# A change to a kernel

A Trainium2 kernel in raw Bass. Each change is traced through the code before it is run; then its result is given, and at the end why.

## The inputs

From the reference program:

~~~python
kernel_name = 'mk_seq_postln_d1_jaxref_r8_3449e5'
~~~

The reference program's inputs, by name, type and shape:

~~~text
L0_attn_x: float32 [2, 1024, 256]
L0_attn_Wq: float32 [256, 256]
L0_attn_Wk: float32 [256, 64]
L0_attn_Wv: float32 [256, 64]
L0_attn_Wo: float32 [256, 256]
L0_ffn_router_w: float32 [8, 256]
L0_ffn_gate_up_proj: float32 [8, 256, 1024]
L0_ffn_down_proj: float32 [8, 512, 256]
L0_ffn_shared_gate_w: float32 [256, 512]
L0_ffn_shared_up_w: float32 [256, 512]
L0_ffn_shared_down_w: float32 [512, 256]
~~~

## The kernel

This version passes the check below. Parts that the changes do not touch are left out, as marked.

~~~python
import concourse.bass as bass
from concourse import mybir
from contextlib import ExitStack
F32 = mybir.dt.float32
BF16 = mybir.dt.bfloat16
I32 = mybir.dt.int32
ALU = mybir.AluOpType
ACT = mybir.ActivationFunctionType
AX = mybir.AxisListType
P = 128
B, T, C = 2, 1024, 256
NTOK = B * T
NH, NG, D = 16, 4, 16
HG = NH // NG
NU = B * NG
E, H, I = 8, 256, 512
KC = C // P
NT = NTOK // P
CH = 512
NCH = NTOK // CH
TPC = CH // P
# ... lines 22 to 28 left out
TH0 = ROW0 + D * len(Q_PART)
# ... lines 30 to 33 left out
SCALE = float(D) ** -0.5
# ... lines 35 to 37 left out
VW = D + 1
VP = 32
# ... lines 40 to 46 left out
def row_max_tiles():
    tiles = []
    for qi in range(NQ):
        w = min(qi + 1, 4) * P
        heads = [[0, 1, 2, 3]] if qi == 0 else [[0, 1], [2], [3]] if qi == 1 else [[h] for h in range(HG)]
        tiles += [(qi, hs[0], len(hs), 0, w, False) for hs in heads]
        if qi >= 4:
            w = (qi - 3) * P
            per = max(1, 4 * P // w) if w != 3 * P else 1
            tiles += [(qi, h, per, 4 * P, w, True) for h in range(0, HG, per)]
    return tiles
def prob_group(s):
    tiles = []
    for j in range(4):
        if s <= j:
            tiles.append((j, 0, j, s, s == 0, s == j))
        else:
            qi, i, at = NQ - 1 - j, s - j - 1, NQ - 2 - 2 * j
            kb = i if i < at else qi if i == at else i - 1
            tiles.append((j, 1, qi, kb, i == 0, s == GROUPS - 1))
    return sorted(tiles, key=lambda tile: tile[2] != tile[3])
def first_tiles(n):
    lots, i = len(JOBS) - FIRST_A, n - FIRST_A
    return range(i * (NA - 1) // lots, (i + 1) * (NA - 1) // lots)
JOBS = [(c, k) for c in (0, 1) for k in (0, 2)] + [(0, 1), (1, 1)] + [(c, k) for c in (2, 3) for k in (0, 2)] + [
    (2, 1), (3, 1)]
NJ = len(JOBS)
DIRECT = 4
FIRST_A, ACT_CASTS = 4, 6
Q_AT, K_AT = (0, (3, 5), 4), (2, (0, 5), 1)
A_TILES = row_max_tiles()
NA = len(A_TILES) + 1
HALF_A = min(t for t, tile in enumerate(A_TILES) if tile[0] >= NQ // 2)
GROUPS = 9
SB = 3
LEAD, AHEAD = 3, 15
# ... lines 83 to 89 stand in the diff
        return u * NA + NA - 1 if last else (u + 1) * NA + LEAD - 1
    if isinstance(u, int) and u == 0:
        return t
    return u * NA + (t - 1 if t < LEAD else t)
def max_stream(u):
    own = [(u, t) for t in range(NA - 1)]
    if u == 0:
        return own
    return own[:LEAD] + [(u - 1, NA - 1)] + own[LEAD:] + ([(u, NA - 1)] if u == NU - 1 else [])
def layer(nc, x_d, xT_d, wq_d, wk_d, wv_d, wo_d, rt_d, gu_d, dn_d, sg_d, su_d, sd_d, cf_d, cb_d, al_d, one_d, zero_d, thq_d, thk_d,
          out_d):
    with ExitStack() as ctx:
        def sb(name, shape, dt=F32):
            return ctx.enter_context(nc.sbuf_tensor(name, shape, dt))
        def sem(name):
# ... lines 105 to 111 stand in the diff
        ps = ctx.enter_context(nc.psum_tensor("ps", [P, 8, 512], F32))
        wgu = sb("wgu", [P, E * KC * 2 * I])
        qk_or_dn = sb("qk_or_dn", [P, E * FC * H])
        qk16 = qk_or_dn[:, :].bitcast(BF16)
        Q6 = [qk16[:, i * HG * T:(i + 1) * HG * T].rearrange("p (h t) -> p h t", h=HG) for i in range(STEP)]
        k_at = STEP * HG * T
        K6 = [qk16[:, k_at + i * T:k_at + (i + 1) * T] for i in range(STEP)]
        wdn = qk_or_dn
        wsg = sb("wsg", [P, KC, I])
        wsu = sb("wsu", [P, KC, I])
        wsd = sb("wsd", [P, FC, H])
        x_all = sb("x_all", [P, NT, C])
        probs = sb("probs", [P, 3 * 4, 512])
        pr2 = probs[:, :, :].rearrange("p a b -> p (a b)")
        xTc = pr2[:, 0:NCH * KC * CH].rearrange("p (c k t) -> p c k t", c=NCH, k=KC)
        x1T = [qk_or_dn[:, 2 * KC * T:3 * KC * T].rearrange("p (k t) -> p k t", k=KC),
               pr2[:, 0:KC * T].rearrange("p (k t) -> p k t", k=KC)]
        rows = sb("rows", [P, NT, C + 1])
        V_all = sb("V_all", [P, NU, NQ, VW])
        Vs = sb("Vs", [P, STEP, NQ, VP])
        yU = sb("yU", [P, 2, 512])
        wq = yU[:, 0, :].rearrange("p (k n) -> p k n", k=KC)
        wkv = yU[:, 1, 0:KC * P].rearrange("p (k n) -> p k n", k=KC)
        wo = sb("wo", [P, KC, C])
        rt = sb("rt", [P, KC, E])
# ... lines 137 to 144 left out
        vT = tmp[NG * D:P, 3840:3840 + CH]
        rest0 = [tmp[:, 2304 + r * CH:2304 + (r + 1) * CH] for r in range(3)]
        yTc = [tmp[:, i * 1024:(i + 1) * 1024].rearrange("p (k t) -> p k t", k=KC) for i in range(3)]
        rdc = [tmp[0:NH, 3072 + i * CH:3072 + (i + 1) * CH] for i in range(2)]
        den = tmp[:, 4096:4096 + 256]
# ... lines 150 to 156 left out
        xsT = [tmp[:, 3584 + i * 256:3584 + (i + 1) * 256].rearrange("p (k t) -> p k t", k=KC) for i in range(2)]
        z = [rows[:, i, 0:C] for i in range(NZ)]
        mx0 = sb("mx0", [P, HG, NQ])
        mx1 = sb("mx1", [P, HG, 4])
        mrest = sb("mrest", [P, HG * NQ])
        mparts = sb("mparts", [P, 3, HG * NQ], BF16)
        mrow = sb("mrow", [3 * HG * NQ, P], BF16)
# ... lines 164 to 183 left out
        after = sb("after", [P, MT, E])
# ... lines 185 to 191 left out
        sel = cf[0:NH, CF_SEL:CF_SEL + P]
# ... lines 193 to 206 left out
        ones = cb[:, CB_ONE:CB_ONE + P]
        s_wq, s_w0, s_x, s_wo, s_wsh, s_wgu, s_wdn = (
            sem(n) for n in ("s_wq", "s_w0", "s_x", "s_wo", "s_wsh", "s_wgu", "s_wdn"))
        s_xT = [sem(f"s_xT{i}") for i in range(NCH)]
        s_prj, s_ph, s_pr, s_pm, s_pl, s_vT, s_vps, s_vev = (
            sem(n) for n in ("s_prj", "s_ph", "s_pr", "s_pm", "s_pl", "s_vT", "s_vps", "s_vev"))
        s_pw = sem("s_pw")
        s_copies, s_kw = sem("s_copies"), sem("s_kw")
        s_dir = [[sem(f"s_dir{i}{c}") for c in range(2)] for i in range(2)]
        s_one, s_seen = [sem(f"s_one{i}") for i in range(STEP)], sem("s_seen")
        s_qk = [sem(f"s_qk{i}") for i in range(STEP)]
        s_vinit, s_vs = sem("s_vinit"), sem("s_vs")
        s_aps, s_amax, s_split, s_mparts, s_mrow = (
            sem(n) for n in ("s_aps", "s_amax", "s_split", "s_mparts", "s_mrow"))
        s_st, s_exp, s_mask, s_pv, s_yev = (sem(n) for n in ("s_st", "s_exp", "s_mask", "s_pv", "s_yev"))
        s_yst = [sem(f"s_yst{i}") for i in range(2)]
        s_den, s_rd, s_rds = sem("s_den"), sem("s_rd"), sem("s_rds")
        s_ch = [sem(f"s_ch{i}") for i in range(NCH)]
        s_rb, s_yn, s_op, s_res, s_bn, s_rstd, s_x1, s_tp, s_x1T, s_lg = (
            sem(n) for n in ("s_rb", "s_yn", "s_op", "s_res", "s_bn", "s_rstd", "s_x1", "s_tp", "s_x1T", "s_lg"))
        s_half = sem("s_half")
        s_zero, s_zf = sem("s_zero"), sem("s_zf")
        s_rt, s_oh, s_rank, s_ez, s_score, s_slot, s_xsc = (
            sem(n) for n in ("s_rt", "s_oh", "s_rank", "s_ez", "s_score", "s_slot", "s_xsc"))
        s_sc = sem("s_sc")
        s_g, s_u, s_sg, s_h, s_dn, s_acc = (sem(n) for n in ("s_g", "s_u", "s_sg", "s_h", "s_dn", "s_acc"))
        s_xs = [sem(f"s_xs{i}") for i in range(2)]
        s_et, s_ete, s_eg, s_eu, s_es, s_eh, s_eht, s_ehe, s_ed = (
            sem(n) for n in ("s_et", "s_ete", "s_eg", "s_eu", "s_es", "s_eh", "s_eht", "s_ehe", "s_ed"))
        s_accd, s_tok = (sem(n) for n in ("s_accd", "s_tok"))
        s_zin = [sem(f"s_zin{i}") for i in range(NZ)]
        s_z, s_zst, s_zmv, s_zrs, s_fin = (sem(n) for n in ("s_z", "s_zst", "s_zmv", "s_zrs", "s_fin"))
        s_out = [sem(f"s_out{i}") for i in range(NZ)]
# ... lines 240 to 242 left out
        def a_bank(u, t):
            if u == 0 and t < NA - 1:
                return t % 3
            return (0, 1, 7)[max_index(u, t, u == NU - 1) % 3]
        block = ctx.enter_context(nc.Block())
        @block.sync
        def _(sp):
            def wait_for(sem, value):
                sp.wait_ge(sem, value)
# ... lines 252 to 254 left out
                load_unit_q(u, i)
                load_unit_k(u, i)
            def load_unit_head(u, i):
                sp.dma_start(Q6[i][0:M_ROWS, :, :].rearrange("p h t -> p (h t)"), zero_d).then_inc(s_qk[i], 16)
                sp.dma_start(K6[i][M_ROWS:ROW0, :], al_d[bass.ds(u * AL_ROWS, AL_ROWS), :]).then_inc(s_qk[i], 16)
            def load_unit_q(u, i):
                for s, part in enumerate(Q_PART):
                    r = ROW0 + s * D
                    sp.dma_start(Q6[i][r:r + D, :, :], qparts_d[part, bass.ds(u * HG * D, HG * D), :]
                                 .rearrange("(h d) t -> d h t", h=HG)).then_inc(s_qk[i], 16)
            def load_unit_k(u, i):
                for s, n in K_RUNS:
                    r = ROW0 + s * D
# ... lines 268 to 274 stand in the diff
                n = HG * NQ
                for p in range(3):
# ... lines 277 to 299 stand in the diff
                if more:
# ... lines 301 to 306 stand in the diff
            def load_rows(i):
                sp.dma_start(Q6[i][M_ROWS:ROW0, :, :].rearrange("p h t -> p (h t)"), one_d).then_inc(s_one[i], 16)
                sp.dma_start(K6[i][0:M_ROWS, :], one_d[0:M_ROWS, 0:T]).then_inc(s_one[i], 16)
                sp.dma_start(Q6[i][TH0:KROWS, :, :].rearrange("p h t -> p (h t)"), thq_d).then_inc(s_one[i], 16)
                sp.dma_start(K6[i][TH0:KROWS, :], thk_d).then_inc(s_one[i], 16)
            def direct_q(i, c):
                n = JOBS.index((c, 0))
                if i == 0:
                    sp.wait_ge(s_copies, n + 1)
                    sp.wait_ge(s_pl, n + 1)
                for h in range(HG):
                    r = (i * HG + h) * D
                    sp.dma_start(Q6[i][ROW0:TH0, h, c * CH:(c + 1) * CH],
                                 wide[n][r:r + D, :, :].rearrange("p s t -> p (s t)")).then_inc(s_dir[i][c], 16)
            def direct_k(i, c):
# ... lines 322 to 325 left out
                sp.dma_start(K6[i][ROW0:TH0, c * CH:(c + 1) * CH],
                             wide[n][i * D:(i + 1) * D, :, :].rearrange("p s t -> p (s t)")).then_inc(s_dir[i][c], 16)
            def store_k(c):
                n, r = JOBS.index((c, 2)), slice(2 * D, 4 * D)
# ... lines 330 to 337 left out
            sp.dma_start(wkv[:, :, 0:NG * D], wk_d.rearrange("(k p) n -> p k n", p=P)).then_inc(s_w0, 16)
            sp.dma_start(wkv[:, :, NG * D:P], wv_d.rearrange("(k p) n -> p k n", p=P)).then_inc(s_w0, 16)
# ... lines 340 to 355 left out
            load_rows(2)
            for n in range(DIRECT, NJ):
                sp.wait_ge(s_pl, n + 1)
                c, k = JOBS[n]
                b, col = c // 2, (c % 2) * CH
                if k < 2:
                    r, m, dst = b * NH * D + k * P, P, qparts_d
                else:
                    r, m, dst = b * NG * D, NG * D, kparts_d
                sp.dma_start(dst[:, r:r + m, col:col + CH].rearrange("a r t -> r a t"),
                             parts0[n][0:m, :, :]).then_inc(s_pw, 16)
            max_rows(0, 0)
            sp.wait_ge(s_kw, 64)
# ... lines 369 to 393 stand in the diff
                sp.dma_start(wdn[:, e * FC * H:(e + 1) * FC * H].rearrange("p (f n) -> p f n", f=FC),
                             dn_d[e].rearrange("(f p) n -> p f n", p=P)).then_inc(s_wdn, 16)
            def load_tile(j, k):
                sp.dma_start(xs[k], xs_d[bass.ds(j * P, P), :]).then_inc(s_xs[k], 16)
            acc_t = acc_d[0:NTOK, :].rearrange("(n p) c -> p n c", p=P)
            for c in range(NCH):
                v = slice(c * TPC, (c + 1) * TPC)
                if c == NCH - 1:
                    sp.wait_ge(s_sc, 16 * NT)
                    load_tile(0, 0)
                    load_tile(1, 1)
                sp.wait_ge(s_acc, TPC * (c + 1))
# ... lines 406 to 410 left out
            sp.wait_ge(s_accd, 16 * NCH)
# ... lines 412 to 414 left out
        def _(pe):
            pe.wait_ge(s_wq, 16)
            def job(n):
# ... lines 418 to 423 left out
                for kc in range(KC):
                    w = wq[:, kc, k * P:(k + 1) * P] if k < 2 else wkv[:, kc, :]
                    mm = pe.matmul(ps[:, 4 + n % 4, :], w, xTc[:, c, kc, :], start=kc == 0, stop=kc == KC - 1)
                mm.then_inc(s_prj, 1)
            def values(c):
# ... lines 429 to 431 left out
                for t in range(TPC):
                    mm = pe.transpose(ps[:, 3, t * NG * D:(t + 1) * NG * D], vT[:, t * P:(t + 1) * P],
                                      cf[NG * D:P, CF_ID + NG * D:CF_ID + P])
                mm.then_inc(s_vps, 1)
            def max_tile(u, k, t):
                bank = a_bank(u, t)
                i = max_index(u, t, u == NU - 1)
                if i >= 3:
                    pe.wait_ge(s_amax, i - 2)
                if t == NA - 1:
                    pe.wait_ge(s_mparts, u + 1)
                    pe.transpose(ps[0:3 * HG * NQ, bank, 0:P // 2].bitcast(BF16),
# ... lines 444 to 447 left out
                for i in range(nh):
                    q = Q6[k][0:KROWS, h0 + i, qi * P:(qi + 1) * P]
                    o = ps[:, bank, i * w:(i + 1) * w]
# ... lines 451 to 455 left out
            def score(u, s, p):
                k, i = u % STEP, u * (4 * GROUPS) + 4 * s + p
# ... lines 458 to 465 left out
            def weigh(u, s):
                pe.wait_ge(s_exp, u * (4 * GROUPS) + 4 * s + 4 + SB)
                if s <= 1:
                    pe.wait_ge(s_yev, u * 2 + s + 1)
                if s < GROUPS - 1:
                    pe.wait_ge(s_mask, u * (GROUPS - 1) + s + 1)
                for p, (j, bank, _, kb, begins, ends) in enumerate(prob_group(s)):
                    mm = pe.matmul(ps[32 * j:32 * j + VP, 2 + bank, :], Vs[:, u % STEP, kb, :],
                                   probs[:, 4 * (s % 3) + p, :], start=begins, stop=ends, skip_group_check=True)
                mm.then_inc(s_pv, 1)
            def some(todo, n):
                for v, t in todo[:n]:
                    if t == 0 and v < STEP:
                        pe.wait_ge(s_one[v], 64)
                    if t == 0 and v < 2:
                        for c in range(2):
                            pe.wait_ge(s_dir[v][c], 16 * (HG + 1))
# ... lines 483 to 486 left out
            def step(u):
                todo = max_stream(u + 1)[AHEAD:] if u + 1 < NU else []
                if u + 2 < NU:
                    todo += max_stream(u + 2)[:AHEAD]
                for s in range(1, GROUPS + 1):
                    at = 0
                    for c in ORDER[s - 1]:
                        if c == "M":
                            some(todo, 1)
                        elif c == "W":
                            weigh(u, s - 1)
                        elif s < GROUPS or u + 1 < NU:
                            score(u + s // GROUPS, s % GROUPS, at)
                            at += 1
                assert not todo
            def first_max(n):
                for t in first_tiles(n):
                    if t in (0, HALF_A):
                        pe.wait_ge(s_dir[0][t // HALF_A], 16 * (HG + 1))
                    max_tile(0, 0, t)
            for n in range(NJ):
                if n == 1:
                    pe.wait_ge(s_w0, 16 * 4)
                job(n)
                if n and JOBS[n - 1][1] == 2:
                    values(JOBS[n - 1][0])
                if n == FIRST_A + 1:
                    pe.wait_ge(s_one[0], 64)
                    pe.wait_ge(s_qk[0], qk_count(0))
                if n > FIRST_A:
                    first_max(n - 1)
            first_max(NJ - 1)
            some(max_stream(1)[:AHEAD], AHEAD)
# ... lines 520 to 526 stand in the diff
            def project(n):
                c, t = n // TPC, n % TPC
                at = TPC - 1 - t if c % 2 else t
                if t == 0:
                    pe.wait_ge(s_yn, c + 1)
                if n == NT // 2:
                    pe.wait_ge(s_rt, 1)
                if n >= 2:
                    pe.wait_ge(s_res, n - 1)
                for kc in range(KC):
                    mm = pe.matmul(ps[:, project_bank(n), 0:C], yTc[c % 3][:, kc, at * P:(at + 1) * P], wo[:, kc, :],
                                   start=kc == 0, stop=kc == KC - 1)
# ... lines 539 to 545 stand in the diff
                        mm = pe.transpose(ps[:, turn_bank[c][kc], t * P:(t + 1) * P],
                                          x_all[:, c * TPC + t, kc * P:(kc + 1) * P], idf)
                    mm.then_inc(s_tp, 1)
            def logits(c):
                pe.wait_ge(s_x1T, KC * (c + 1 if c < 2 else NCH))
                for t in range(TPC):
                    at = (c % 2) * TPC + t
                    for kc in range(KC):
                        mm = pe.matmul(ps[:, logit_bank[c // 2], at * E:(at + 1) * E],
                                       x1T[c // 2][:, kc, at * P:(at + 1) * P], rt[:, kc, :],
# ... lines 556 to 562 stand in the diff
                    for c in LAST_ORDER[s - 1]:
                        if c == "S":
                            score(u, s, at)
                            at += 1
                        elif c == "W":
                            weigh(u, s - 1)
                        elif c == "R":
                            spread(spreads)
                            spreads += 1
                        elif c == "P":
# ... lines 573 to 579 stand in the diff
                step(u)
            last_step()
            def gate_up(n):
                c, f = n // FC, n % FC
                if n == 0:
                    pe.wait_ge(s_exp, SB + NU * 4 * GROUPS)
                if n == 1:
                    pe.wait_ge(s_yev, 2 * NU + 2)
                if n >= 2:
                    pe.wait_ge(s_h, n - 1)
                for w, bank, done in ((wsg, 0, s_g), (wsu, 1, s_u)):
                    for kc in range(KC):
                        mm = pe.matmul(ps[:, gate_bank(n) + bank, :], w[:, kc, f * P:(f + 1) * P],
                                       x1T_part(c)[:, kc, :], start=kc == 0, stop=kc == KC - 1)
                    mm.then_inc(done, 1)
            def down(c):
                pe.wait_ge(s_h, FC * (c + 1))
                for t in range(TPC):
                    n = c * TPC + t
                    if n == 0:
                        pe.wait_ge(s_res, NT)
# ... lines 601 to 606 left out
            def rows_T(j):
# ... lines 608 to 611 left out
                for kc in range(KC):
                    mm = pe.transpose(ps[:, 6, kc * P:(kc + 1) * P], xs[k][:, kc * P:(kc + 1) * P], idf)
                mm.then_inc(s_et, 1)
            def rank():
                pe.wait_ge(s_oh, 2)
                flat = oh16[:, :, :].rearrange("p n e -> p (n e)")
                pe.matmul(ps[:, 7, 0:NT * E], tri, flat, start=True, stop=False, skip_group_check=True)
                for n in range(NT - 1):
                    later = ps[:, 7, (n + 1) * E:NT * E].rearrange("p (n e) -> p n e", e=E)
                    pe.matmul(later, ones, oh16[:, n:n + 1, :].broadcast_to([P, NT - 1 - n, E]), start=False,
                              stop=n == NT - 2, skip_group_check=True)
                for n in range(NT):
                    mm = pe.matmul(ps[:, 6, 256:256 + E], ones, oh16[:, n, :], start=n == 0, stop=n == NT - 1)
# ... lines 625 to 641 stand in the diff
            logits(2)
            logits(3)
            gate_up(6)
            rank()
            gate_up(7)
            for c in range(1, NCH):
                if c + 1 < NCH:
                    gate_up(FC * (c + 1))
                    gate_up(FC * (c + 1) + 1)
                else:
                    pe.wait_ge(s_slot, 1)
                    rows_T(0)
                    rows_T(1)
                down(c)
                if c + 1 < NCH:
# ... lines 657 to 659 left out
            def expert_up(j):
# ... lines 661 to 665 left out
                for half_i, done in ((0, s_eg), (1, s_eu)):
                    for kc in range(KC):
                        mm = pe.matmul(ps[:, 2 * (1 - k) + half_i, :], xsT[k][:, kc, :],
                                       wgu[:, bass.ds(e * (KC * 2 * I) + (kc * 2 * I + half_i * I), I)],
                                       start=kc == 0, stop=kc == KC - 1)
# ... lines 671 to 679 left out
            def expert_down(j):
# ... lines 681 to 683 left out
                for f in range(FC):
                    mm = pe.matmul(ps[:, 7, 0:H], ehT[j % 2][:, f, :],
                                   wdn[:, bass.ds(experts[j] * (FC * H) + f * H, H)],
# ... lines 687 to 700 left out
        def _(act):
            def put_values(c):
                act.wait_ge(s_vps, c + 1)
                b = c // 2
                for t in range(TPC):
                    kb = (c % 2) * TPC + t
                    ins = act.activation(V_all[:, b * NG:(b + 1) * NG, kb, 0:D],
                                         ps[:, 3, t * NG * D:(t + 1) * NG * D].rearrange("p (g d) -> p g d", g=NG),
                                         ACT.Copy)
                ins.then_inc(s_vev, 1)
            for n in range(NJ):
                c, k = JOBS[n]
                m = P if k < 2 else NG * D
# ... lines 714 to 723 left out
                if k == 2:
                    if c >= 1:
                        act.wait_ge(s_vps, c)
                    act.activation(vT, ps[NG * D:P, 4 + n % 4, :], ACT.Copy).then_inc(s_vT, 1)
# ... lines 728 to 730 left out
                    act.wait_ge(s_pr, n + 1)
                    act.activation(parts0[n][0:m, 1, :], rest0[n % 3][0:m, :], ACT.Copy).then_inc(s_pm, 1)
            def weights(u, s):
                for p in range(4):
                    act.wait_ge(s_st, u * (4 * GROUPS) + 4 * s + p + 1)
                    if p == 0:
                        act.wait_ge(s_pv, u * GROUPS + s + 1)
                    act.activation(probs[:, 4 * (s % 3) + p, :], ps[:, 4 + (4 * s + p) % SB, :], ACT.Exp, scale=SCALE
                                   ).then_inc(s_exp, 1)
            def copy_turned(c):
                for kc in range(KC):
                    act.wait_ge(s_tp, KC * c + kc + 1)
                    act.activation(x1T_part(c)[:, kc, :], ps[:, turn_bank[c][kc], :], ACT.Copy).then_inc(s_x1T, 1)
# ... lines 744 to 756 stand in the diff
                act.activation(yU[:, 1, :], ps[:, 3, :], ACT.Copy).then_inc(s_yev, 1)
            weights(0, 0)
            for u in range(NU):
                step(u, last=u == NU - 1)
            def odds(b):
                v = slice(b * NT // 2, (b + 1) * NT // 2)
                act.wait_ge(s_rt, ROUTE_OPS * b + 2)
                act.activation(score[:, v], top[:, v], ACT.Exp, scale=-1.0).then_inc(s_ez, 1)
            for n in range(NCH * FC):
                act.wait_ge(s_g, n + 1)
                if n >= 2:
                    act.wait_ge(s_h, n - 1)
                if n == 4:
                    copy_turned(2)
# ... lines 771 to 778 stand in the diff
                k = j % 2
                act.wait_ge(s_et, j + 1)
                if j >= 2:
                    act.wait_ge(s_eu, j - 1)
                act.activation(xsT[k].rearrange("p k t -> p (k t)"), ps[:, 6, 0:C], ACT.Copy).then_inc(s_ete, 1)
                act.activation(tok[:, j:j + 1], xs[k][:, C:C + 1], ACT.Copy).then_inc(s_tok, 1)
            def silu(j):
                k = j % 2
                act.wait_ge(s_eg, j + 1)
                if j >= 2:
                    act.wait_ge(s_eh, j - 1)
                act.activation(esG[k], ps[:, 2 * (1 - k), :], ACT.Silu).then_inc(s_es, 1)
            def hidden_T(j):
# ... lines 792 to 806 left out
        def _(dve):
# ... lines 808 to 813 left out
            for n in range(NJ):
                m = P if JOBS[n][1] < 2 else NG * D
# ... lines 816 to 833 left out
            dve.wait_ge(s_vev, NCH)
# ... lines 835 to 837 left out
            dve.memset(credit[:, 3:4], 0.0).then_inc(s_yst[0], 16)
            dve.memset(credit[:, 4:5], 0.0).then_inc(s_yst[1], 16)
            def split_max(u):
                dve.wait_ge(s_amax, max_index(u, NA - 2) + 1)
                dve.tensor_tensor(mx0[:, :, 4:NQ], mx0[:, :, 4:NQ], mx1[:], ALU.max).then_inc(s_split, 1)
                dve.wait_ge(s_split, u * 4 + 1)
                m = mx0[:, :, :].rearrange("p h q -> p (h q)")
                dve.tensor_scalar(mparts[:, 0, :], m, -1.0, None, ALU.mult).then_inc(s_split, 1)
                dve.wait_ge(s_split, u * 4 + 2)
                dve.scalar_tensor_tensor(mrest[:], m, -1.0, mparts[:, 0, :], ALU.mult, ALU.subtract
                                         ).then_inc(s_split, 1)
                dve.wait_ge(s_split, u * 4 + 3)
                dve.tensor_copy(mparts[:, 1, :], mrest[:]).then_inc(s_split, 1)
                dve.wait_ge(s_split, u * 4 + 4)
                dve.tensor_tensor(mparts[:, 2, :], mrest[:], mparts[:, 1, :], ALU.subtract).then_inc(s_mparts, 1)
            def turned_max(u):
                dve.wait_ge(s_aps, max_index(u, NA - 1, u == NU - 1) + 1)
                if u > 0:
# ... lines 856 to 864 stand in the diff
                    if t == NA - 1:
                        turned_max(v)
                    else:
# ... lines 868 to 887 stand in the diff
            def scale_rows(c):
                dve.wait_ge(s_rstd, c + 1)
                for n in range(c * TPC, (c + 1) * TPC):
                    ins = dve.tensor_scalar(x_all[:, n, :], x_all[:, n, :], mv[:, n, 0:1], rstd[:, n:n + 1],
                                            ALU.subtract, ALU.mult)
                ins.then_inc(s_x1, 1)
            count = [0]
            def chain(ins):
                count[0] += 1
                ins.then_inc(s_rt, 1)
                dve.wait_ge(s_rt, count[0])
            def choose(b):
                v = slice(b * NT // 2, (b + 1) * NT // 2)
# ... lines 901 to 913 left out
            def confidence(b):
                v = slice(b * NT // 2, (b + 1) * NT // 2)
                dve.wait_ge(s_ez, b + 1)
                chain(dve.tensor_scalar(score[:, v], score[:, v], 1.0, None, ALU.add))
                dve.reciprocal(score[:, v], score[:, v]).then_inc(s_score, 1)
            def hidden(n):
# ... lines 920 to 922 left out
                if f == 0 and c >= 2:
                    dve.wait_ge(s_dn, TPC * (c - 1))
                elif f >= 1 and c >= 1:
                    dve.wait_ge(s_dn, TPC * c)
                dve.tensor_tensor(hidden_part(c, f), sG[n % 2], ps[:, gate_bank(n) + 1, :], ALU.mult).then_inc(s_h, 1)
            def accumulate(c):
                for n in range(c * TPC, (c + 1) * TPC):
# ... lines 930 to 943 left out
                chain(dve.tensor_scalar(start[:], start[:], float(P), None, ALU.mult))
                chain(dve.tensor_tensor(place[:], ps[:, 7, 0:NT * E].rearrange("p (n e) -> p n e", e=E),
                                        start[:, :].rearrange("p (o e) -> p o e", o=1).broadcast_to([P, NT, E]), ALU.add))
                chain(dve.tensor_tensor(place[:], place[:], oh[:], ALU.mult))
                chain(dve.tensor_reduce(slotf[:], place[:], AX.X, ALU.add))
                chain(dve.tensor_copy(slot[:], slotf[:]))
                chain(dve.tensor_tensor(after[:], cf[:, CF_J:CF_J + MT].rearrange("p (j o) -> p j o", o=1)
                                        .broadcast_to([P, MT, E]),
                                        end[:, :].rearrange("p (o e) -> p o e", o=1).broadcast_to([P, MT, E]), ALU.is_ge))
                chain(dve.tensor_reduce(etf[:], after[:], AX.X, ALU.add))
                chain(dve.tensor_scalar(etf[:], etf[:], float(E - 1), None, ALU.min))
                dve.tensor_copy(et[:], etf[:]).then_inc(s_slot, 1)
# ... lines 956 to 977 stand in the diff
            hidden(5)
            choose(1)
            confidence(1)
            hidden(6)
            slots()
            hidden(7)
            for c in range(1, NCH):
                if c + 1 < NCH:
                    hidden(FC * (c + 1))
                accumulate(c)
                if c + 1 < NCH:
                    for f in range(1, FC):
# ... lines 990 to 1020 left out
        def _(pool):
            pool.memset(V_all[:, :, :, D:VW], 1.0).then_inc(s_vinit, 1)
            pool.memset(Vs[:], 0.0).then_inc(s_vinit, 1)
            pool.memset(rows[:, :, 0:C], 0.0).then_inc(s_zero, 1)
            for i in range(NZ):
                pool.memset(rows[:, i::NZ, C:C + 1], float(NTOK + i)).then_inc(s_zero, 1)
            pool.memset(half[:], -0.5).then_inc(s_half, 1)
            for n in range(NJ):
                m = P if JOBS[n][1] < 2 else NG * D
# ... lines 1030 to 1037 left out
            pool.wait_ge(s_vev, NCH)
            def values(u, k):
                pool.tensor_copy(Vs[:, k, :, 0:VW], V_all[:, bass.ds(u, 1), :, :].rearrange("p o n d -> p (o n) d")
# ... lines 1041 to 1043 left out
            def load_gate_up(e):
                pool.dma_start(wgu[:, e * KC * 2 * I:(e + 1) * KC * 2 * I].rearrange("p (k n) -> p k n", k=KC),
# ... lines 1046 to 1058 left out
            def zero_slots():
                pool.wait_ge(s_zero, 1 + NZ)
                xs_t = xs_d.rearrange("(n p) c -> p n c", p=P)
                pool.dma_start(xs_t[:, 0:NT, :], rows[:]).then_inc(s_zf, 16)
                pool.dma_start(xs_t[:, NT:MT, :], rows[:, 0:MT - NT, :]).then_inc(s_zf, 16)
                pool.dma_start(acc_d[NTOK:NTOK + NZ, :], rows[0:NZ, 0, 0:C]).then_inc(s_zf, 16)
            zero = pool.to_reg(0.0)
            def mask_probs(u, s):
                pool.wait_ge(s_exp, u * (4 * GROUPS) + 4 * s + 1 + SB)
                tile = probs[:, 4 * (s % 3), :].rearrange("p (h t) -> p h t", h=HG)
                pool.affine_select(tile, tile, [[0, HG], [1, P]], ALU.is_ge, zero, base=0, channel_multiplier=-1
                                   ).then_inc(s_mask, 1)
            def inverse_root(c, done, value, out_sem, n_out):
                v = slice(c * TPC, (c + 1) * TPC)
                pool.wait_ge(done, value)
                pool.tensor_scalar(rstd[:, v], mv[:, v, 1], EPS, None, ALU.add).then_inc(s_half, 1)
                pool.wait_ge(s_half, n_out)
                pool.tensor_tensor(rstd[:, v], rstd[:, v], half[:, v], ALU.pow).then_inc(out_sem, 1)
# ... lines 1077 to 1084 stand in the diff
                    if s == 3 and u == NU - 2:
                        zero_slots()
                    if s in (3, 5) and u == 0:
                        load_half_x(s // 5)
                    if s in (3, 5) and u == 1:
                        load_weights(s // 5)
                    if s in (3, 5) and 2 <= u < NU - 2:
                        load_gate_up(2 * u - 4 + s // 5)
            pool.wait_ge(s_zf, 48)
            pool.tensor_copy(rows[:, :, C], cf[:, CF_TOK:CF_TOK + NT]).then_inc(s_xsc, 1)
            for b in range(B):
                pool.wait_ge(s_score, b + 1)
                for n in range(b * NT // 2, (b + 1) * NT // 2):
                    pool.tensor_scalar(rows[:, n, 0:C], x_all[:, n, :], score[:, n:n + 1], None, ALU.mult
                                       ).then_inc(s_xsc, 1)
                if b == 0:
                    for c in range(2, NCH):
                        inverse_root(c, s_bn, 2 * TPC * (c + 1), s_rstd, c + 2)
            pool.wait_ge(s_slot, 1)
            for n in range(NT):
                pool.wait_ge(s_xsc, n + 2)
                pool.indirect_dma_start(xs_d, bass.IndirectOffsetOnAxis(ap=slot[:, n:n + 1], axis=0), rows[:, n, :],
                                        None).then_inc(s_sc, 16)
            pool.wait_ge(s_sc, 16 * NT)
            pool.wait_ge(s_accd, 16 * NCH)
            def fetch(j):
# ... lines 1111 to 1113 left out
                pool.indirect_dma_start(z[j % NZ], None, acc_d, bass.IndirectOffsetOnAxis(ap=tok[:, j:j + 1], axis=0)
# ... lines 1115 to 1121 left out
            def store(j):
                pool.wait_ge(s_fin, j + 1)
                pool.indirect_dma_start(out_d, bass.IndirectOffsetOnAxis(ap=tok[:, j:j + 1], axis=0), z[j % NZ], None
# ... lines 1125 to 1134 left out
def constants():
# ... lines 1136 to 1139 left out
    cf[0:NH, CF_SEL:CF_SEL + P] = np.arange(P)[None, :] % NH == np.arange(NH)[:, None]
# ... lines 1141 to 1154 left out
    slopes = np.array([base * base ** i for i in range(NG)], np.float32).astype(np.float64)
    rest = np.arange(T)[None, :] * slopes[:, None] / SCALE
    al = np.zeros((NG, AL_ROWS, T), bf16)
# ... lines 1158 to 1160 left out
    al = np.concatenate([al.reshape(NG * AL_ROWS, T)] * B)
    one = np.ones((AL_ROWS, HG * T), bf16)
    zero = np.zeros((M_ROWS, HG * T), bf16)
    at = np.array([t for t in range(T) if t % P and t % SUBS == 0])
    thk = (np.arange(T)[None, :] >= at[:, None]).astype(bf16)
    thq = np.tile(np.where(np.arange(T)[None, :] < at[:, None], -1e37, 0), (1, HG)).astype(bf16)
    return {"cf": cf, "cb": cb, "al": al, "one": one, "zero": zero, "thq": thq, "thk": thk}
def kernel(L0_attn_x, L0_attn_Wq, L0_attn_Wk, L0_attn_Wv, L0_attn_Wo, L0_ffn_router_w, L0_ffn_gate_up_proj,
# ... lines 1169 to 1173 left out
    arrays = {
        "x": x, "xT": np.ascontiguousarray(x.T), "wq": L0_attn_Wq, "wk": L0_attn_Wk, "wv": L0_attn_Wv,
        "wo": np.asarray(L0_attn_Wo).reshape(NH, D, C).transpose(1, 0, 2).reshape(NH * D, C),
# ... lines 1177 to 1182 left out
    aps = [nc.dram_tensor(f"in_{n}", a.shape, mybir.dt.from_np(a.dtype), kind="ExternalInput").ap()
           for n, a in arrays.items()]
    out = nc.dram_tensor("out", (NTOK + NZ, C), F32, kind="ExternalOutput").ap()
    layer(nc, *aps, out)
    r = run_bass_kernel_spmd(nc, [{f"in_{n}": a for n, a in arrays.items()}], core_ids=[0])
    return r.results[0]["out"][:NTOK].reshape(B, T, C)
~~~

## The check

Each version is built for the chip and then run in the instruction-level simulator with its race detector on. The run must end, and the outputs must be finite and agree with the reference within bounds. A version can fail by a data race, a semaphore race, a deadlock, NaN or inf, wrong values, a read of memory that it has not written, or a refusal by the build. The simulator fills memory that was never written with NaN and refuses most reads of bytes that still belong to an earlier tile.

## Change 1, to the kernel above

~~~diff
--- before.py
+++ after.py
@@ -83,7 +83,7 @@
 LONG, SHORT = "SMSMSMWMSM", "SMSMSMWMS"
 ORDER = (SHORT, LONG) * 4 + (SHORT,)
 ROUTE_OPS = 7
-LAST_ORDER = ("SSSWS", "SSSWS", "SRSSWRS", "SPSPSPWPS", "SPSPSPWPS", "SSSWS", "STSSWS", "SLSSWS", "W")
+LAST_ORDER = ("SRSSWRS", "SPSPSWS", "SPSPSWS", "SPSPSWS", "SPSPSWS", "SSTSWS", "SLSSWS", "SSTSWS", "W")
 assert NA % 2 == 0 and GROUPS % STEP == 0 and sum(o.count("M") for o in ORDER) == NA
 def max_index(u, t, last=False):
     if t == NA - 1:
@@ -105,7 +105,7 @@
             return ctx.enter_context(nc.semaphore(name))
         qparts_d = nc.dram_tensor("qparts", [3, NU * HG * D, T], BF16, kind="Internal").ap()
         kparts_d = nc.dram_tensor("kparts", [3, NU * D, T], BF16, kind="Internal").ap()
-        yT_d = nc.dram_tensor("yT", [2, 4, VP, B * NH, P], F32, kind="Internal").ap()
+        yT_d = nc.dram_tensor("yT", [2, B, 4, VP, NH, P], F32, kind="Internal").ap()
         rden_d = nc.dram_tensor("rden", [B, 2, 4, NH, P], F32, kind="Internal").ap()
         xs_d = nc.dram_tensor("xs", [MT * P, C + 1], F32, kind="Internal").ap()
         acc_d = nc.dram_tensor("acc", [NTOK + NZ, C], F32, kind="Internal").ap()
@@ -268,7 +268,7 @@
                     sp.dma_start(K6[i][r:r + n * D, :], kparts_d[0:n, bass.ds(u * D, D), :]).then_inc(s_qk[i], 16)
             def store_y(u, bank):
                 wait_for(s_yev, u * 2 + (bank + 1 + 2))
-                sp.dma_start(yT_d[bank].rearrange("j d h t -> (j d) h t")[:, bass.ds(u * HG, HG), :],
+                sp.dma_start(yT_d[bank, u // NG].rearrange("j d h t -> (j d) h t")[:, u % NG * HG:(u % NG + 1) * HG, :],
                              yU[:, bank, :].rearrange("p (h t) -> p h t", h=HG)).then_inc(s_yst[bank], 16)
             def max_rows(u, i, last=False):
                 sp.wait_ge(s_amax, max_index(u, NA - 1, last) + 1)
@@ -277,23 +277,23 @@
                     sp.dma_start(Q6[i][p:p + 1, :, :].rearrange("o h t -> o (h t)")
                                  .rearrange("o (a b) -> o a b", a=n),
                                  mrow[p * n:(p + 1) * n, :]).then_inc(s_mrow, 16)
-            def load_den(b):
-                sp.dma_start(den[:, b * P:(b + 1) * P],
-                             yT_d[:, :, D, b * NH:(b + 1) * NH, :].rearrange("a j h t -> (a j) h t")
-                             ).then_inc(s_den, 16)
-            def store_rden(b):
-                sp.wait_ge(s_rd, b + 1)
-                sp.dma_start(rden_d[b].rearrange("a j h t -> (a j h) t"),
-                             den[:, b * P:(b + 1) * P]).then_inc(s_rds, 16)
-                sp.wait_ge(s_rds, 16 * (b + 1))
+            def load_den(c):
+                b, r = c // 2, c % 2 * TPC * NH
+                sp.dma_start(den[r:r + TPC * NH, b * P:(b + 1) * P],
+                             yT_d[c % 2, b, :, D]).then_inc(s_den, 16)
+            def store_rden(c):
+                b, r = c // 2, c % 2 * TPC * NH
+                sp.wait_ge(s_rd, c + 1)
+                sp.dma_start(rden_d[b, c % 2].rearrange("j h t -> (j h) t"),
+                             den[r:r + TPC * NH, b * P:(b + 1) * P]).then_inc(s_rds, 16)
             def load_yT(c):
                 b, n = c // 2, D // KC
                 for kc in range(KC):
-                    for j in range(TPC):
-                        sp.dma_start(yTc[c % 3][:, kc, j * P:(j + 1) * P],
-                                     yT_d[c % 2, j, kc * n:(kc + 1) * n, b * NH:(b + 1) * NH, :]
-                                     ).then_inc(s_ch[c], 16)
+                    sp.dma_start(yTc[c % 3][:, kc, :].rearrange("p (j t) -> p j t", j=TPC),
+                                 yT_d[c % 2, b, :, kc * n:(kc + 1) * n].rearrange("j d h t -> (d h) j t")
+                                 ).then_inc(s_ch[c], 16)
             def load_rden(c):
+                sp.wait_ge(s_rds, 16 * (c + 1))
                 sp.dma_start(rdc[c % 2].rearrange("h (j t) -> h j t", j=TPC),
                              rden_d[c // 2, c % 2].rearrange("j h t -> h j t")).then_inc(s_ch[c], 16)
             def step(u, k, last=False, more=True):
@@ -301,6 +301,18 @@
                     sp.wait_ge(s_pv, u * GROUPS + 3)
                     load_unit(u + 2, (k + 2) % STEP)
                 store_y(u, 0)
+                if u == NU - 2:
+                    for c in range(2):
+                        store_rden(c)
+                    for c in range(2):
+                        load_rden(c)
+                if last:
+                    sp.wait_ge(s_yst[0], 16 * (NU + 1))
+                    load_den(2)
+                    load_yT(2)
+                    store_rden(2)
+                    sp.wait_ge(s_rb, 1)
+                    load_rden(2)
                 if not last:
                     max_rows(u + 1, (k + 1) % STEP, u == NU - 2)
                 store_y(u, 1)
@@ -369,25 +381,18 @@
             sp.wait_ge(s_pw, 16 * (NJ - DIRECT))
             for u in range(NU):
                 if u == NU - 2:
-                    load_den(0)
+                    for c in range(2):
+                        load_den(c)
                     for c in range(2):
                         load_yT(c)
                 step(u, u % STEP, last=u == NU - 1, more=u + 2 < NU)
-                if u == NU - 2:
-                    store_rden(0)
-                    for c in range(2):
-                        load_rden(c)
-            for i in range(2):
-                sp.wait_ge(s_yst[i], 16 * (NU + 1))
-            load_den(1)
-            load_yT(2)
-            store_rden(1)
-            for c in range(2, NCH):
-                sp.wait_ge(s_rb, c - 1)
-                load_rden(c)
-                if c == 2:
-                    sp.wait_ge(s_op, TPC)
-                    load_yT(3)
+            sp.wait_ge(s_yst[1], 16 * (NU + 1))
+            load_den(3)
+            sp.wait_ge(s_op, TPC)
+            load_yT(3)
+            store_rden(3)
+            sp.wait_ge(s_rb, 2)
+            load_rden(3)
             for e in (0, 1, 2, 3, 6, 7, 4, 5):
                 if e == 4:
                     sp.wait_ge(s_u, 2 * FC)
@@ -520,7 +525,7 @@
             for p in range(4):
                 score(0, 0, p)
             def spread(c):
-                pe.wait_ge(s_ch[c], 16 * (KC * TPC + 1))
+                pe.wait_ge(s_ch[c], 16 * (KC + 1))
                 if c >= 2:
                     pe.wait_ge(s_x1T, KC * 2)
                 pe.matmul(ps[:, spread_bank[c], :], sel, rdc[c % 2], start=True, stop=True).then_inc(s_rb, 1)
@@ -539,7 +544,9 @@
                 mm.then_inc(s_op, 1)
             def turn(c):
                 pe.wait_ge(s_x1, c + 1)
-                if c >= 1:
+                if c == 0:
+                    pe.wait_ge(s_res, 2 * TPC)
+                else:
                     pe.wait_ge(s_x1T, KC * c)
                 for kc in range(KC):
                     for t in range(TPC):
@@ -556,7 +563,7 @@
                                        start=kc == 0, stop=kc == KC - 1)
                 mm.then_inc(s_lg, 1)
             def last_step():
-                u, spreads, projects = NU - 1, 0, 0
+                u, spreads, projects, turns = NU - 1, 0, 0, 0
                 pe.wait_ge(s_wo, 32)
                 for s in range(1, GROUPS + 1):
                     at = 0
@@ -573,7 +580,8 @@
                             project(projects)
                             projects += 1
                         elif c == "T":
-                            turn(0)
+                            turn(turns)
+                            turns += 1
                         else:
                             logits(0)
             for u in range(NU - 1):
@@ -625,17 +633,18 @@
                 mm.then_inc(s_rank, 1)
             pe.wait_ge(s_wsh, 48)
             gate_up(0)
-            turn(1)
             gate_up(1)
             logits(1)
+            spread(2)
             gate_up(2)
+            for n in range(NT // 2, NT - TPC):
+                project(n)
+            spread(3)
             gate_up(3)
-            spread(2)
-            spread(3)
-            for n in range(NT // 2, NT):
+            for n in range(NT - TPC, NT):
                 project(n)
+            turn(2)
             down(0)
-            turn(2)
             gate_up(4)
             turn(3)
             gate_up(5)
@@ -744,13 +753,15 @@
             def step(u, last=False):
                 for s in range(1, GROUPS):
                     weights(u, s)
-                    if last and s == GROUPS - 2:
+                    if last and s == GROUPS - 3:
                         copy_turned(0)
                     if s == 4:
                         act.wait_ge(s_pv, u * GROUPS + 4 + 3)
                         act.wait_ge(s_yst[0], u * 16 + 16)
                         act.activation(yU[:, 0, :], ps[:, 2, :], ACT.Copy).then_inc(s_yev, 1)
-                if not last:
+                if last:
+                    copy_turned(1)
+                else:
                     weights(u + 1, 0)
                 act.wait_ge(s_pv, u * GROUPS + GROUPS + 3)
                 act.wait_ge(s_yst[1], u * 16 + 16)
@@ -771,8 +782,6 @@
                 if n == 5:
                     copy_turned(3)
                 act.activation(sG[n % 2], ps[:, gate_bank(n), :], ACT.Silu).then_inc(s_sg, 1)
-                if n == 0:
-                    copy_turned(1)
                 if n in (1, 5):
                     odds(n // 5)
             def rows_T(j):
@@ -856,9 +865,10 @@
                     dve.wait_ge(s_mrow, u * 48)
                 dve.tensor_copy(mrow[:], ps[0:3 * HG * NQ, a_bank(u, NA - 1), 0:P // 2].bitcast(BF16)
                                 ).then_inc(s_amax, 1)
-            def invert(b):
-                dve.wait_ge(s_den, 16 * (b + 1))
-                dve.reciprocal(den[:, b * P:(b + 1) * P], den[:, b * P:(b + 1) * P]).then_inc(s_rd, 1)
+            def invert(c):
+                r, v = c % 2 * TPC * NH, slice(c // 2 * P, (c // 2 + 1) * P)
+                dve.wait_ge(s_den, 16 * (c + 1 if c >= 2 else 2))
+                dve.reciprocal(den[r:r + TPC * NH, v], den[r:r + TPC * NH, v]).then_inc(s_rd, 1)
             split_max(0)
             for u in range(1, NU):
                 for v, t in max_stream(u):
@@ -868,20 +878,22 @@
                         reduce_tile(v, t)
                         if t == NA - 2:
                             split_max(v)
-                        if u == NU - 1 and t == NA - 9:
-                            invert(0)
+                        if u == NU - 1 and t in (24, 25):
+                            invert(t - 24)
             def normalise(c):
                 dve.wait_ge(s_rb, c + 1)
                 dve.tensor_tensor(yTc[c % 3], yTc[c % 3],
                                   ps[:, spread_bank[c]:spread_bank[c] + 1, :].broadcast_to([P, KC, CH]), ALU.mult
                                   ).then_inc(s_yn, 1)
-            def residual(c):
-                for n in range(c * TPC, (c + 1) * TPC):
+            def residual(c, rows):
+                for n in rows:
                     dve.wait_ge(s_op, n + 1)
                     dve.tensor_tensor(x_all[:, n, :], ps[:, project_bank(n), 0:C], x_all[:, n, :], ALU.add
                                       ).then_inc(s_res, 1)
                     dve.wait_ge(s_res, n + 1)
                     dve.bn_stats(bst[:, n, :], x_all[:, n, :]).then_inc(s_bn, 1)
+                if rows[-1] + 1 < (c + 1) * TPC:
+                    return
                 for i, n in enumerate(range(c * TPC, (c + 1) * TPC)):
                     dve.wait_ge(s_bn, 2 * TPC * c + i + 1)
                     dve.bn_aggr(mv[:, n, :], bst[:, n, :]).then_inc(s_bn, 1)
@@ -956,22 +968,24 @@
             dve.wait_ge(s_x, 32)
             normalise(0)
             normalise(1)
-            residual(0)
-            residual(1)
+            residual(0, range(0, 4))
+            residual(1, range(4, 6))
             scale_rows(0)
+            residual(1, range(6, 8))
             scale_rows(1)
+            invert(2)
             hidden(0)
-            invert(1)
+            invert(3)
             hidden(1)
+            normalise(2)
             choose(0)
             confidence(0)
             hidden(2)
+            residual(2, range(8, 12))
+            normalise(3)
+            scale_rows(2)
             hidden(3)
-            normalise(2)
-            normalise(3)
-            residual(2)
-            residual(3)
-            scale_rows(2)
+            residual(3, range(12, 16))
             scale_rows(3)
             accumulate(0)
             hidden(4)
@@ -1077,8 +1091,9 @@
             for u in range(NU):
                 for s in range(GROUPS - 1):
                     mask_probs(u, s)
-                    if u == NU - 1 and s in (5, 7):
-                        inverse_root(s // 7, s_bn, 2 * TPC * (s // 7 + 1), s_rstd, s // 7 + 2)
+                    if u == NU - 1 and s in (4, 6):
+                        c = s // 2 - 2
+                        inverse_root(c, s_bn, 2 * TPC * (c + 1), s_rstd, c + 2)
                     if s == 1 and u + 2 < NU:
                         pool.wait_ge(s_pv, u * GROUPS + 3)
                         values(u + 2, (u + 2) % STEP)
~~~

### Trace

1. Hunks in order.
- LAST_ORDER: new placement of spreads (R), projections (P), turns (T) and logits (L) in PE's last unit.
- yT_d becomes [2, B, 4, VP, NH, P]; store_y indexes it by u // NG and u % NG.
- load_den and store_rden go from per batch (128 partitions) to per chunk (64 partitions). The wait on s_rds leaves store_rden and enters load_rden. load_yT uses one DMA per kc.
- SP step: at u == 6 both store_rden then both load_rden; in the last step load_den(2), load_yT(2), store_rden(2), load_rden(2). The SP tail handles chunk 3.
- PE: spread waits for KC + 1 DMAs, turn(0) waits s_res 8, turns are counted, and the tail is reordered.
- ACT: copy_turned(0) at s == 6, copy_turned(1) before the last yU evacuation.
- DVE: invert per chunk, residual over row ranges, reordered tail. Pool: inverse_root at s 4 and 6.

2. LAST_ORDER counts. "SRSSWRS", "SPSPSWS", "SSTSWS" and "SLSSWS" each hold four S and one W. P appears 2 × 4 = 8 times, R twice, T twice and L once. Projections 0 to 7 end in s = 5, T is at s = 6 and 8, and L is at 7. The sequence is complete.

3. yT layout. store_y for u = 7 takes yT_d[bank, 1], heads 12:16, giving [(j d) = 128, 4, 128] against yU [128, 4, 128]. load_yT reads 8 d values × 16 h = 128 partitions. The stride of d is NH*P = 16 × 128, so (d h) merges, and j, t match TPC × 128. load_den reads 4 × 16 × 128 elements into den[64, 128]. All agree.

4. s_ch count: two yT loads and one rden load give 48 = 16 * (KC + 1). PE waits for the full total, so in-flight mixing does no harm.

5. Does load_den(2) see the stored y? `sp.wait_ge(s_yst[0], 16 * (NU + 1))` is 144, that is 16 from the memset plus eight stores. ACT waited for each earlier store before releasing yU, so only the last is in flight. For batch 0 at u == 6, SP has passed store_y of unit 5, whose s_yev came after ACT's wait for unit 4's store. Units 0 to 3 are in DRAM.

6. s_den. load_den(0) and load_den(1) are issued back to back. invert uses `16 * (c + 1 if c >= 2 else 2)`, so c = 0 and c = 1 both wait for 32, the full total of the two. Chunk 2 waits 48 while load_den(3) is not yet issued: SP first passes store_rden(2), which needs s_rd 3, hence invert(2). Chunk 3 waits 64. This semaphore is sound.

7. s_rds. The removed line `sp.wait_ge(s_rds, 16 * (b + 1))` stood right after each store. Now at u == 6 SP runs:
- wait s_rd >= 1, store rden 0, s_rds += 16;
- wait s_rd >= 2, store rden 1, s_rds += 16;
- load_rden(0): wait s_rds >= 16, read rden_d[0, 0];
- load_rden(1): wait s_rds >= 32.

Can the wait for 16 be met by something other than store 0? Between the two stores SP waits only on s_rd 2, which DVE's invert(1) raises with no regard to s_rds. Both stores may be in flight on one semaphore. The Trainium skill's DMA page says that each engine posts its own +1, that completion is not FIFO per issuing engine, and that two DMAs sharing one semaphore let a wait for 16·(k+1) pass before DMA k has landed. So 9 increments from store 0 and 7 from store 1 give 16 with rden_d[0, 0] partly old.

8. Does any other line order it? invert(0) and invert(1) are separated on DVE by max tile work, which makes an overlap less likely in time but is no ordering. store_rden(1) has no wait on s_rds. load_rden(0) has only that wait. Nothing closes it. The load could also read rden_d bytes of store 0 that have not landed, but the ambiguous wait comes before that read.

9. Later s_rds use: store 2 is issued after load_rden(1) waited for 32, and load_rden(2) waits 48 with only store 2 in flight. Store 3 follows that wait, and its load waits 64. Only the value 16 is ambiguous.

10. Deadlock at u == 6? SP blocks on s_rd 2 before max_rows(7). DVE's invert(1) comes at t = 25 of unit 7, a tile PE issues inside step(6), and its s_den needs loads issued before SP's step 6. No cycle.

11. Deadlock in the last step? SP blocks on s_rd 3. DVE reaches invert(2) after scale_rows(1), needing inverse_root(1) in Pool's s = 6, s_bn 16 and projections 0 to 7. rdc 0 and 1 are already loaded, so PE does not need SP. turn(0) waits s_res 8: residual(1, 6..8) follows scale_rows(0), whose rstd comes from Pool at s = 4, fed by scores PE issues before T. ACT's copy_turned(1) needs turn(1) at s = 8, which needs scale_rows(1). It resolves.

12. Tail. DVE's invert(3) needs load_den(3), after store_y(7, 1), which ACT releases. spread(2) precedes gate_up(2), and projections 8 to 11 need normalise(2), after hidden(1). Projection 10 waits s_res 9: residual(2) follows hidden(2), whose gate_up(2) is already issued. Projection 14 waits s_res 13, after hidden(3), whose gate_up(3) is issued. down(0) waits s_res 16. No cycle. s_bn for chunk 1 runs 8 → 10 → 12 → 16, matching its waits.

13. Memory. x1T[0] covers fp32 columns 4096 to 6144, which is Q6[2]; units 6 and 7 use slots 0 and 1, so early copy_turned(1) touches no live Q. rdc[0] is reloaded after s_rb 1. The bank tables for spread, project and turn are left out and are not judged. reciprocal on partitions 64 to 127 is a legal start.

14. Weighing: the schedule, shapes and counts hold. One fault remains, the wait for s_rds >= 16 with two 16-increments outstanding. It is structural and independent of values, and would be met in unit 6. The forecast is a semaphore race reported by the detector; a data race on rden_d is its consequence. The remaining doubt is whether the detector treats same-queue increments as ordered, although the full-total wait of invert suggests it does not.

Verdict before the run: it fails with a semaphore race (chance of passing: 14 in 100).

### Result

The version failed with a semaphore race.

~~~text
SemaphoreRace: SP (I-277) waits for semaphore $149 s_rds >= 16, which can be met by SP (I-273) (incremented it to 16) and also by SP (I-275) (incremented it to 32): on hardware the wait may pass after either.
~~~

## Trying a fix

Step 7 found this fault. The message's wait `s_rds >= 16` is the one in load_rden(0); I-273 is the store made by store_rden(0) and I-275 the one made by store_rden(1), which takes the count to 32. The repair tried here makes that wait count both stores, as `invert` already does on s_den.

~~~diff
--- before.py
+++ after.py
@@ -294,5 +294,5 @@
                                  ).then_inc(s_ch[c], 16)
             def load_rden(c):
-                sp.wait_ge(s_rds, 16 * (c + 1))
+                sp.wait_ge(s_rds, 16 * (c + 1 if c >= 2 else 2))
                 sp.dma_start(rdc[c % 2].rearrange("h (j t) -> h j t", j=TPC),
                              rden_d[c // 2, c % 2].rearrange("j h t -> h j t")).then_inc(s_ch[c], 16)
~~~

Chunks 0 and 1 now both wait for 32, the full total of the two stores issued before either load, so neither store can stand in for the other. Chunks 2 and 3 keep 48 and 64, each with one store in flight. No count changes and no new cycle arises, since both stores are issued before the first wait. The remaining doubt is a second fault in the reordered tail, above all in the PSUM bank tables, which are left out. Chance of passing: 83 in 100.

The patched version passed the check.

The passing run confirms the cause and bears out the count of 32; the patched version was not run on a chip. The patch cures the fault: `load_rden(0)` can pass only on the full total of both stores. Counting both stores is one repair, not the only one: a semaphore for each store, or `store_rden(1)` issued after the wait for 16, would also remove the ambiguity. It gives up the overlap of `load_rden(0)` with the second store, whose data that load does not read. All else of the change stays, and no other printed wait shows the same slip.

## Why change 1 failed

The deciding rule comes from the Trainium skill's DMA page: a DMA's 16 arrives as single increments from engines that finish independently, so two DMAs in flight on one semaphore can reach 16 together before either has landed. Before the change, the wait straight after each store left only one in flight. A chip could be harmed: `load_rden(0)` could read stale `rden_d[0, 0]` and put wrong reciprocals into `rdc[0]` (not run).

The trace in hindsight. The forecast was right, and step 7 decided it; step 8 found no other line that orders the two stores. The recounts of 48 for `s_ch`, 144 for `s_yst[0]` and 32 for `s_den` hold.

Step 10 holds where it says "DVE's invert(1) comes at t = 25 of unit 7, a tile PE issues inside step(6)". In `max_stream(7)` t = 25 lies well past `AHEAD`, 15, so PE does issue it in `step(6)`, and the items with t 24 or 25 in that stream are tiles of `v` = 7 only.

The failing result settles the doubt in step 14: same-queue increments are not treated as ordered. Step 13 left the bank tables unjudged; the patched version passed with them as they are, and it supports steps 10 to 12.

To carry over. When a wait that directly followed each DMA moves behind a second DMA on the same semaphore, check whether its value is still the full total of all increments that can be in flight when it passes. An increment that it does not count is safe only if it is ordered after the wait or after the increments that the wait counts. If it is ordered after neither, wait for the full total, give each DMA its own semaphore, or issue the second DMA after the wait.
